# A change to a kernel

A Trainium2 kernel in raw Bass. Each change is traced through the code before it is run; then its result is given, and at the end why.

## The inputs

From the reference program:

~~~python
kernel_name = 'mk_perceiver_d2_seqx_r8_4eccc6'
~~~

The reference program's inputs, by name, type and shape:

~~~text
x: float32 [8, 32, 256]
ctx_2048: float32 [8, 512, 256]
mask_BxS2_bk0: bool [8, 512]
L0_attn_norm_w: float32 [256]
L0_attn_norm_b: float32 [256]
L0_attn_x_proj_w: float32 [256, 256]
L0_attn_dt_proj_w: float32 [256, 128]
L0_attn_dt_proj_b: float32 [256]
L0_attn_A_log: float32 [256, 64]
L0_attn_D_param: float32 [256]
L0_attn_out_proj_w: float32 [256, 256]
L0_ffn_gate_w: float32 [256, 64]
L0_ffn_bias: float32 [64]
L0_ffn_w_gate: float32 [64, 256, 96]
L0_ffn_w_up: float32 [64, 256, 96]
L0_ffn_w_down: float32 [64, 96, 256]
L0_ffn_ws_gate: float32 [256, 96]
L0_ffn_ws_up: float32 [256, 96]
L0_ffn_ws_down: float32 [96, 256]
L1_xattn_Wq: float32 [256, 256]
L1_xattn_bq: float32 [256]
L1_xattn_Wkv: float32 [256, 512]
L1_xattn_bkv: float32 [512]
L1_xattn_Wp: float32 [256, 256]
L1_xattn_bp: float32 [256]
L1_attn_W_in: float32 [1024, 256]
L1_attn_conv_w: float32 [512, 1, 4]
L1_attn_conv_b: float32 [512]
L1_attn_W_out: float32 [256, 512]
L1_attn_W_mlp1: float32 [1024, 256]
L1_attn_W_mlp2: float32 [256, 1024]
L1_ffn_gate_weight: float32 [16, 256]
L1_ffn_w_gate: float32 [16, 256, 176]
L1_ffn_w_up: float32 [16, 256, 176]
L1_ffn_w_down: float32 [16, 176, 256]
L1_ffn_ws_gate: float32 [256, 352]
L1_ffn_ws_up: float32 [256, 352]
L1_ffn_ws_down: float32 [352, 256]
~~~

## The kernel

This version passes the check below. Parts that the changes do not touch are left out, as marked.

~~~python
import concourse.bass as bass
from concourse import mybir
from contextlib import ExitStack
F32 = mybir.dt.float32
BF16 = mybir.dt.bfloat16
F16 = mybir.dt.float16
I16 = mybir.dt.int16
I32 = mybir.dt.int32
ALU = mybir.AluOpType
ACT = mybir.ActivationFunctionType
AX = mybir.AxisListType
ds = bass.ds
P = 128
B, L, D = 8, 32, 256
T = B * L
TC = T // P
KC = D // P
S = 512
# ... lines 19 to 25 left out
K_PARTS = 3
KPS = 2
# ... lines 28 to 30 left out
E0, K0, F0 = 64, 6, 96
G0, KG0 = 8, 4
CAP0 = 2 * (T * K0 // E0)
# ... lines 34 to 48 left out
        self.eng, self.sem, self.n = eng, sem, 0
# ... lines 50 to 100 left out
        nc.tensor.matmul(bank[:, 0:width * P].rearrange("p (a b) -> p a b", a=width), g["identb"][:, :], moving,
                         start=True, stop=True)
# ... lines 103 to 107 left out
        last = nc.tensor.matmul(out[:, j, :], g["onesb"][0:K_PARTS * 32, :], g["bias_rows"][:, cols], start=False, stop=True)
# ... lines 109 to 126 left out
    def sb(name, shape, dt=F32):
        return ctx.enter_context(nc.sbuf_tensor(name, shape, dt))
    def banks(name):
        return ctx.enter_context(nc.psum_tensor(name, [P, 8, 512], F32))
    def sem(name):
        return ctx.enter_context(nc.semaphore(name))
# ... lines 133 to 135 left out
    g["ident"] = sb("ident", [P, P])
    g["identb"] = sb("ident_bf16", [P, P], BF16)
    g["ones"] = sb("ones", [P, P])
    g["onesb"] = sb("ones_bf16", [P, P], BF16)
    g["before"] = sb("before_bf16", [P, P], BF16)
# ... lines 141 to 157 left out
def xattn0_stage(nc, d, g):
    ctx, sb, banks, sem = scope(nc)
    x, ident, identb = g["x"], g["ident"], g["identb"]
    with ctx:
# ... lines 162 to 175 left out
        ps = banks("a_psum")
# ... lines 177 to 202 left out
        with nc.Block() as block:
# ... lines 204 to 234 left out
            def _(dve):
                step = Steps(dve, chain)
                dve.wait_ge(bkv_in, 16)
                for q in range(K_PARTS):
                    src = ([bkv] + bias_rest)[q]
# ... lines 240 to 336 left out
def scan_stage(nc, d, g):
    ctx, sb, banks, sem = scope(nc)
    x, ident = g["x"], g["ident"]
    DCH = D // P
    NT = 4
# ... lines 342 to 346 left out
    with ctx:
# ... lines 348 to 369 left out
        ps = banks("b_psum")
# ... lines 371 to 405 left out
        out_psum = sem("b_out_psum")
# ... lines 407 to 419 left out
        with nc.Block() as block:
            @block.sync
            def _(sp):
# ... lines 423 to 429 left out
                src = d["c_scratch"].rearrange("(g n) t -> g (n t)", n=NT)
                for q in range(4):
                    part = slice(q * TILES // 4, (q + 1) * TILES // 4)
                    sp.dma_start(cb[:, part, :], src[part, :].partition_broadcast(P)).then_inc(cb_in, 16)
# ... lines 434 to 454 left out
            def _(dve):
# ... lines 456 to 473 left out
                nc.vector.tensor_scalar(sp_u, sp_e, 1.0, None, ALU.add).then_inc(spu_ready, 1)
# ... lines 475 to 485 left out
                nc.vector.tensor_tensor(dtT[:, :, :], sp_d, sp_relu, ALU.add).then_inc(dt_ready, 1)
# ... lines 487 to 492 left out
                def scan(m):
# ... lines 494 to 497 left out
                    nc.vector.tensor_tensor_scan(h[s][:, :], dA[s % 2][:, :], ps[:, 2 * (s % 2):2 * (s % 2) + 2, :]
                                                 .rearrange("p a b -> p (a b)"), 0.0, ALU.mult, ALU.add).then_inc(h_ready, 1)
                def pair(m, s):
                    dve.wait_ge(hc_ready, m + 1)
                    hv = h[s][:, :].rearrange("p (t n q) -> p t n q", t=TC, n=NT)
                    nc.vector.tensor_tensor(hv[:, :, 0:NT // 2], hv[:, :, 0:NT // 2], hv[:, :, NT // 2:NT],
                                            ALU.add).then_inc(pair_ready, 1)
# ... lines 505 to 512 left out
                dve.wait_ge(out_psum, 1)
                step(nc.vector.tensor_tensor(x[:, :, :], x[:, :, :], ps[:, 6:8, 0:D], ALU.add))
            @block.scalar
            def _(act):
# ... lines 517 to 541 left out
                def decay(c, n, m, s):
                    act.wait_ge(h_ready, m + (UN - 1))
                    out = dA[s % 2][:, :].rearrange("p (t n b l) -> p t n b l", t=TC, n=NT, l=L)
                    src = dtT[:, c, :].rearrange("p (t b l) -> p t b l", t=TC, l=L)[:, :, :, 1:L]
# ... lines 546 to 550 left out
                    if m == TILES + UN:
                        act.wait_ge(y_psum, 1)
                        nc.scalar.activation(yT[:, 0, :], ps[:, 4, 0:T], ACT.Copy).then_inc(yT_ready, 1)
                tiles_of(decay)
            @block.tensor
            def _(pe):
# ... lines 557 to 559 left out
                transpose_tokens(nc, ps[:, 1, :], z, ident).then_inc(zT_psum, 1)
# ... lines 561 to 587 left out
                for c in range(DCH):
                    last = nc.tensor.matmul(ps[:, 4 + c, 0:T], ident[:, :], zDT[:, c, :], start=True, stop=False,
                                            skip_group_check=True)
# ... lines 591 to 608 left out
                def sum_states(c, n, m, s):
# ... lines 610 to 616 left out
                    for j in range(NT // 2):
                        last = nc.tensor.matmul(ps[:, 4 + c, 0:T], ident[:, :], hv[:, j], start=False, stop=False,
                                                skip_group_check=True)
                    last.then_inc(y_added, 1)
                    if n == TILES - 1:
                        nc.tensor.matmul(ps[:, 4 + c, 0:T], g["zeros"][:, :], zDT[:, c, :], start=False, stop=True,
                                         skip_group_check=True).then_inc(y_psum, 1)
# ... lines 624 to 626 left out
                project(1).then_inc(out_psum, 1)
# ... lines 628 to 633 left out
def route1(nc, dve, step, r, sem_exp):
# ... lines 635 to 643 left out
    nc.vector.tensor_tensor(r.w[:, :, :], r.sel[:, :, :], r.ext[:, :, 0:E1], ALU.mult).then_inc(r.w_ready, 1)
class Space:
    pass
GRP = 4
NGRP = E0 // GRP
PAIRS = GRP // 2
SLOTS = GRP * CAP0
HALF = P // 2
# ... lines 652 to 655 left out
SPLIT_AT = 4
FAR = 4096.0
def load_experts0(sp, g, d, grp, s):
    sp.dma_start(g["w0"][s][:, 0:WGU0], d["w0gu"][grp]).then_inc(g["w0_in"][s], 16)
    sp.dma_start(g["w0"][s][0:F0, WGU0:SLOT0], d["w0dn"][grp]).then_inc(g["w0_in"][s], 16)
def route0(nc, step, r, sem_sel):
    step(nc.vector.tensor_tensor(r.ext[:, :, 0:E0], r.scores[:, :, :],
                                 r.bias[:, :].unsqueeze(1).to_broadcast([P, TC, E0]), ALU.add))
    per = E0 // G0
# ... lines 665 to 668 left out
    step(nc.vector.tensor_tensor(r.gext[:, :, 0:G0], r.m8[:, :, :, 0], r.m8[:, :, :, 1], ALU.add))
# ... lines 670 to 673 left out
    step(nc.vector.tensor_scalar(r.gneg[:, :, :], r.gmask[:, :, :], NEG, -NEG, ALU.mult, ALU.add))
    e4 = r.ext[:, :, 0:E0].rearrange("p t (q e) -> p t q e", q=G0)
    step(nc.vector.tensor_tensor(e4, e4, r.gmask[:, :, :].unsqueeze(3).to_broadcast([P, TC, G0, per]), ALU.mult))
    step(nc.vector.tensor_tensor(e4, e4, r.gneg[:, :, :].unsqueeze(3).to_broadcast([P, TC, G0, per]), ALU.add))
# ... lines 678 to 680 left out
    nc.vector.tensor_tensor(r.selb[:, :, :], r.rep[:, :, 0:E0], r.ext[:, :, 0:E0], ALU.not_equal).then_inc(sem_sel, 1)
    step(nc.vector.tensor_tensor(r.sel[:, :, :], r.rep[:, :, 0:E0], r.ext[:, :, 0:E0], ALU.not_equal))
    step(nc.vector.tensor_scalar(r.pos[:, :, :], r.sel[:, :, :], -FAR, FAR, ALU.mult, ALU.add))
def weigh0(nc, step, r, sem_w):
    step(nc.vector.tensor_tensor(r.w[:, :, :], r.sel[:, :, :], r.scores[:, :, :], ALU.mult))
    step(nc.vector.tensor_reduce(r.sum[:, :], r.w[:, :, :], AX.X, ALU.add))
    step(nc.vector.reciprocal(r.sum[:, :], r.sum[:, :]))
# ... lines 688 to 693 stand in the diff
    def sem(name):
        g["spent_late"].append(new_sem(name))
        return g["spent_late"][-1]
    x, ident = g["x"], g["ident"]
    XT, GU, AT, ST, OUT, ACC = range(6)
    with ctx:
        gate_w = sb("c_gate_w", [P, KC, E0])
        xn = sb("c_xn", [P, TC, D])
        xnT = sb("c_xnT", [P, KC, T])
        xp = [sb(f"c_xn_part{q}", [P, TC, D], BF16) for q in range(3)]
# ... lines 704 to 717 stand in the diff
        r = Space()
        r.scores = sb("c_scores", [P, TC, E0])
        r.ext = sb("c_ext", [P, TC, E0 + 8 - K0])
        r.rep = sb("c_rep", [P, TC, E0 + 8 - K0])
        r.sel = sb("c_sel", [P, TC, E0])
        r.selb = sb("c_selb", [P, TC, E0], BF16)
        r.w = sb("c_w", [P, TC, E0])
        r.pos = sb("c_pos", [P, TC, E0])
        r.top = sb("c_top", [P, TC, 8])
        r.sum = sb("c_sum", [P, TC])
        r.bias = sb("c_bias", [P, E0])
# ... lines 729 to 737 left out
        scale = sb("c_scale", [P, KPS * H])
        rscale = sb("c_rscale", [P, KPS * H])
        rest = g["early_rest"]
        ps = banks("c_psum")
        acc = [ps[:, ACC, t * D:(t + 1) * D] for t in range(TC)]
# ... lines 743 to 749 stand in the diff
        early_banks = [ps[:, 6 + s, :] for s in range(2)]
        kq_ready = sem("c_kq_ready")
        part0_ready = sem("c_part0_ready")
        krest_ready = sem("c_krest_ready")
        part1_ready = sem("c_part1_ready")
# ... lines 755 to 757 left out
        pads_ready = sem("c_pads_ready")
# ... lines 759 to 762 left out
        part_ready = sem("c_part_ready")
        rest_ready = sem("c_rest_ready")
# ... lines 765 to 768 left out
        shared_a_ready = sem("c_shared_a_ready")
        shared_aT_done = sem("c_shared_aT_done")
        shared_aT_ready = sem("c_shared_aT_ready")
        sel_ready = sem("c_sel_ready")
        w_ready = sem("c_w_ready")
# ... lines 774 to 780 stand in the diff
        silu_ready = sem("c_silu_ready")
        a_ready = sem("c_a_ready")
        aT_done = sem("c_aT_done")
        aT_ready = sem("c_aT_ready")
# ... lines 785 to 791 stand in the diff
            @block.sync
            def _(sp):
                sp.dma_start(gate_w[:, :, :], d["gatec"]).then_inc(small_in, 16)
                sp.dma_start(r.bias[:, :], d["bias0"]).then_inc(small_in, 16)
                load_context(sp, d, g, EARLY_PROJECTED - 1)
# ... lines 797 to 802 left out
                for grp in range(4, NGRP):
                    sp.wait_ge(down_done, grp - 3)
                    load_experts0(sp, g, d, grp, grp % 4)
            @block.gpsimd
            def _(pool):
                nc.gpsimd.memset(r.ext[:, :, E0:], NEG).then_inc(pads_ready, 1)
                nc.gpsimd.memset(r.gext[:, :, G0:], NEG).then_inc(pads_ready, 1)
# ... lines 810 to 817 stand in the diff
                pool.wait_ge(part_ready, 2)
                pool.wait_ge(rest_ready, 1)
                nc.gpsimd.tensor_tensor(xp[2][:, :, :], xr[:, :, :], xp[1][:, :, :], ALU.subtract).then_inc(part_ready, 1)
                for spent in g["spent"]:
# ... lines 822 to 836 stand in the diff
                        nc.gpsimd.tensor_tensor(rest[m % 2][:, :, :], g["early_k"][m][:, :, :], g["early_parts"][m][:, 0],
                                                ALU.subtract).then_inc(krest_ready, 1)
                    if at == 1 and 0 <= m < EARLY_PROJECTED:
                        pool.wait_ge(part1_ready, m + 1)
                        pool.wait_ge(krest_ready, m + 1)
                        nc.gpsimd.tensor_tensor(g["early_parts"][m][:, 2], rest[m % 2][:, :, :], g["early_parts"][m][:, 1],
                                                ALU.subtract).then_inc(g["early_split"], 1)
                pool.wait_ge(g["early_split"], EARLY_PROJECTED)
            @block.vector
            def _(dve):
                step = Steps(dve, chain)
                ln.vector(dve, step, xn, x, xn_ready)
                dve.wait_ge(pads_ready, 2)
                dve.wait_ge(small_in, 32)
                dve.wait_ge(scores_ready, 1)
                route0(nc, step, r, sel_ready)
                dve.wait_ge(count_done, 1)
                nc.vector.tensor_tensor(r.pos[:, :, :], r.pos[:, :, :], count_psum, ALU.add).then_inc(pos_ready, 1)
                dve.wait_ge(pos_ready, 1)
# ... lines 856 to 884 stand in the diff
                    axes = [P, KPS * H, HD]
                    if at == 0:
                        dve.wait_ge(g["early_read"], len(FIRST_HALVES) + len(SECOND_HALVES))
                        step(nc.vector.tensor_reduce(am[:, :], k3, AX.X, ALU.max, apply_absolute_value=True))
                        step(nc.vector.tensor_scalar(scale[:, :], am[:, :], 1.0 / 127.0, 1e-8, ALU.mult, ALU.max))
                        step(nc.vector.reciprocal(rscale[:, :], scale[:, :]))
                    else:
                        step(nc.vector.tensor_tensor(i3, k3, rscale[:, :].unsqueeze(2).to_broadcast(axes), ALU.mult))
                        nc.vector.tensor_tensor(k3, i3, scale[:, :].unsqueeze(2).to_broadcast(axes), ALU.mult).then_inc(kq_ready, 1)
                        dve.wait_ge(kq_ready, m + 1)
                def values_max(q):
                    cols = slice(q * D // 4, (q + 1) * D // 4)
# ... lines 897 to 902 stand in the diff
                                        ps[:, GU, 0:TC * GU0].rearrange("p (t f) -> p t f", t=TC)[:, :, F0:], ALU.mult)\
# ... lines 904 to 918 stand in the diff
                    elif 0 <= it - QUANTIZE_AT - 2 * EARLY_PROJECTED < 4:
                        values_max(it - QUANTIZE_AT - 2 * EARLY_PROJECTED)
                dve.wait_ge(added, NGRP)
                step(nc.vector.tensor_tensor(x[:, :, :], x[:, :, :], ps[:, ACC, :].rearrange("p (t c) -> p t c", t=TC), ALU.add))
            @block.scalar
            def _(act):
# ... lines 925 to 929 left out
                nc.scalar.activation(xnT[:, :, :], ps[:, OUT, :].rearrange("p (k t) -> p k t", k=KC),
                                     ACT.Copy).then_inc(xnT_ready, 1)
# ... lines 932 to 934 left out
                nc.scalar.activation(xp[0][:, :, :], xn[:, :, :], ACT.Copy).then_inc(part_ready, 1)
                act.preload_act_table(ACT.Silu)
                act.wait_ge(rest_ready, 1)
                nc.scalar.activation(xp[1][:, :, :], xr[:, :, :], ACT.Copy).then_inc(part_ready, 1)
                keep_half(nc, act, g, 7, early_banks[1])
                keep_half(nc, act, g, 8, early_banks[0])
                act.wait_ge(shared_done, 1)
# ... lines 942 to 948 stand in the diff
                        act.wait_ge(gu_done, grp - 1)
                    nc.scalar.activation(xT[grp % 2][:, :, 0:SLOTS], xt_psum, ACT.Copy).then_inc(xT_ready, 1)
# ... lines 951 to 963 stand in the diff
                def split1(m):
                    act.wait_ge(krest_ready, m + 1)
                    nc.scalar.activation(g["early_parts"][m][:, 1], rest[m % 2][:, :, :], ACT.Copy).then_inc(part1_ready, 1)
                for it in range(NGRP + 4):
                    if it < NGRP:
                        keep_gathered(it)
                    if it == 0:
# ... lines 971 to 980 stand in the diff
                    if at == 1 and 0 <= m < EARLY_PROJECTED:
                        split1(m)
            @block.tensor
            def _(pe):
# ... lines 985 to 995 left out
                transpose_tokens(nc, ps[:, OUT, :], xn, ident).then_inc(xnT_done, 1)
# ... lines 997 to 1009 left out
                for t in range(TC):
                    for u, part in ((0, gate_s), (1, up_s)):
                        at = t * GU0 + u * F0
# ... lines 1013 to 1016 left out
                nc.tensor.matmul(ps[:, ACC, :].rearrange("p (a b) -> p a b", a=4), g["zeros"][:, :],
                                 g["zeros"][:, :].unsqueeze(1).to_broadcast([P, 4, P]), start=True, stop=False,
                                 skip_group_check=True)
# ... lines 1020 to 1023 left out
                    last = nc.tensor.matmul(count_psum[:, t, :], g["before"][:, :], r.selb[:, t, :], start=(t == 0), stop=True)
                last.then_inc(count_done, 1)
                pe.wait_ge(part_ready, 3)
                pe.wait_ge(pos_ready, 1)
                def turn_shared():
                    pe.wait_ge(shared_a_ready, 1)
                    for t in range(TC):
                        last = nc.tensor.transpose(at_psum[:, t, :], shared_a[:, t, :], ident[:, :])
                    last.then_inc(shared_aT_done, 1)
                def down_shared():
                    pe.wait_ge(shared_aT_ready, 1)
                    for t in range(TC):
                        nc.tensor.matmul(acc[t], shared_aT[:, t, :], down_s, start=False, stop=False, skip_group_check=True)
                def gather(grp):
                    pe.wait_ge(pick_ready, grp + 1)
                    if grp >= 1:
                        pe.wait_ge(xT_ready, grp)
# ... lines 1041 to 1055 stand in the diff
                            for h in range(2):
                                e = 2 * q + h
                                last = nc.tensor.matmul(gu_psum[h * HALF:(h + 1) * HALF, q, :],
                                                        xT[grp % 2][:, k, e * CAP0:e * CAP0 + HALF], w[:, k, e, :],
# ... lines 1060 to 1066 stand in the diff
                        pe.wait_ge(shared_aT_ready, 1)
                    for q in range(PAIRS):
# ... lines 1069 to 1087 stand in the diff
                            last = nc.tensor.matmul(out_psum[h * HALF:(h + 1) * HALF, q, :],
                                                    aT[grp % 2][:, q, h * HALF:(h + 1) * HALF], w[:, 2 * q + h, :],
                                                    start=True, stop=True, skip_group_check=True)
# ... lines 1091 to 1102 stand in the diff
                        gather(it)
# ... lines 1104 to 1116 stand in the diff
                        add_back(it - 4)
def moe1_stage(nc, d, g):
    ctx, sb, banks, sem = scope(nc)
    x, ident, identb = g["x"], g["ident"], g["identb"]
    PARTS = K_PARTS * 32
    LAG = 2
    with ctx:
# ... lines 1124 to 1126 left out
        silu = [sb(f"f_silu{s}", [P, T]) for s in range(2)]
        prod = [sb(f"f_prod{s}", [P, T]) for s in range(2)]
        a = [sb(f"f_a{s}", [P, T]) for s in range(3)]
        wparts = sb("f_w_parts", [P, TC, PARTS], BF16)
        wrest = [sb(f"f_w_rest{q}", [P, TC, E1]) for q in range(K_PARTS - 1)]
# ... lines 1132 to 1143 left out
        ps = banks("f_psum")
# ... lines 1145 to 1148 left out
        acc = [ps[:, 6 + t, 0:D] for t in range(TC)]
# ... lines 1150 to 1153 left out
        pads_ready = sem("f_pads_ready")
# ... lines 1155 to 1158 left out
        r.w_ready = sem("f_w_ready")
        score_ready = sem("f_score_ready")
        max_ready = sem("f_max_ready")
        wpart_ready = sem("f_wpart_ready")
        wrest_ready = sem("f_wrest_ready")
# ... lines 1164 to 1169 left out
        a_ready = sem("f_a_ready")
        down_done = sem("f_down_done")
        acc_done = sem("f_acc_done")
        with nc.Block() as block:
# ... lines 1174 to 1177 left out
            def _(pool):
                nc.gpsimd.memset(r.ext[:, :, E1:], NEG).then_inc(pads_ready, 1)
                nc.gpsimd.memset(wparts[:, :, :], 0.0).then_inc(pads_ready, 1)
            @block.vector
            def _(dve):
# ... lines 1183 to 1185 left out
                def multiply(c):
                    dve.wait_ge(silu_ready, c + 1)
                    if c < SHARED1:
                        nc.vector.tensor_tensor(a[c % 3][:, :], silu[c % 2][:, :], up_psum[c % 2], ALU.mult).then_inc(a_ready, 1)
# ... lines 1190 to 1192 left out
                def weigh(c):
                    dve.wait_ge(prod_ready, c - SHARED1 + 1)
                    dve.wait_ge(spread_ready, c - SHARED1 + 1)
                    dve.wait_ge(down_done, c - 2)
                    nc.vector.tensor_tensor(a[c % 3][:, :], prod[c % 2][:, :], w_psum[c % 2], ALU.mult).then_inc(a_ready, 1)
                def split_weights():
                    for q in range(K_PARTS):
                        src = ([r.w] + wrest)[q][:, :, :]
                        own = wparts[:, :, 32 * q:32 * q + E1]
                        if q == 0:
                            dve.wait_ge(r.w_ready, 1)
                        else:
                            dve.wait_ge(wrest_ready, q)
                        nc.vector.tensor_copy(own, src).then_inc(wpart_ready, 1)
                        if q < K_PARTS - 1:
                            dve.wait_ge(wpart_ready, q + 1)
                            nc.vector.tensor_tensor(wrest[q][:, :, :], src, own, ALU.subtract).then_inc(wrest_ready, 1)
                dve.wait_ge(pads_ready, 2)
# ... lines 1211 to 1221 left out
            def _(act):
                ln.scalar(act)
                act.wait_ge(xnT_psum, 1)
                nc.scalar.activation(xnT[:, :, :], ps[:, 6, :].rearrange("p (k t) -> p k t", k=KC),
                                     ACT.Copy).then_inc(xnT_ready, 1)
# ... lines 1227 to 1230 left out
                for c in range(CHUNKS1):
                    act.wait_ge(gu_ready, c + 1)
                    if 2 <= c < SHARED1 + 2:
                        act.wait_ge(a_ready, c - 1)
                    elif c >= SHARED1 + 2:
                        act.wait_ge(prod_ready, c - SHARED1 - 1)
                    nc.scalar.activation(silu[c % 2][:, :], gate_psum[c % 2], ACT.Silu).then_inc(silu_ready, 1)
                    if c == SHARED1 - 1:
                        act.wait_ge(wT_done, 1)
                        nc.scalar.activation(wT[:, :], wT_psum, ACT.Copy).then_inc(wT_ready, 1)
            @block.tensor
            def _(pe):
                keep_warm(nc, g, ps[:, 7, :], 14)
                pe.wait_ge(xn_ready, 1)
                transpose_tokens(nc, ps[:, 6, :], xn, ident).then_inc(xnT_psum, 1)
# ... lines 1246 to 1252 left out
                def gate_up(c):
                    if c % LOAD1 == 0:
                        pe.wait_ge(g["w1_in"][c // LOAD1], 16)
                    if 2 <= c < SHARED1 + 2:
                        pe.wait_ge(a_ready, c - 1)
                    elif c >= SHARED1 + 2:
                        pe.wait_ge(prod_ready, c - SHARED1 - 1)
                    for u, out in ((0, gate_psum), (1, up_psum)):
                        for k in range(KC):
                            at = (u * KC + k) * P
# ... lines 1263 to 1265 left out
                def spread(c):
                    if c == SHARED1:
                        pe.wait_ge(wT_ready, 1)
                        pe.wait_ge(g["owner_ready"], K_PARTS + 1)
                    if c >= SHARED1 + 2:
                        pe.wait_ge(a_ready, c - 1)
                    nc.tensor.matmul(w_psum[c % 2], g["owner"][:, c - SHARED1, :], wT[:, :], start=True,
                                     stop=True).then_inc(spread_ready, 1)
                def turn_weights():
                    pe.wait_ge(wpart_ready, K_PARTS)
# ... lines 1276 to 1278 left out
                def down(c):
                    pe.wait_ge(a_ready, c + 1)
# ... lines 1281 to 1285 left out
                    if c < CHUNKS1 - 1:
                        last.then_inc(down_done, 1)
# ... lines 1288 to 1309 left out
PRODUCTS = ((0, 0), (0, 1), (0, 2), (1, 0), (1, 1), (2, 0))
# ... lines 1311 to 1340 left out
def load_keys(queue, d, dst, done, head, cols, rows=range(len(PRODUCTS))):
    parts = d["kT_scratch"].rearrange("(q c) n -> q c n", q=K_PARTS)
# ... lines 1343 to 1345 left out
def last_keys(queue, src, dst, done, head, rows=range(len(PRODUCTS))):
# ... lines 1347 to 1349 left out
def turn_queries(nc, g, flatb, heads):
    for n, hd in enumerate(heads):
        for t in range(TC):
            at = (n * TC + t) * P
# ... lines 1354 to 1362 left out
PART_SLOTS = 5
# ... lines 1364 to 1366 left out
def kv_stage(nc, d, g):
    ctx, sb, banks, sem = scope(nc)
    x, ident, identb = g["x"], g["ident"], g["identb"]
    STEPS = NKC // KPS
    KEYS = KPS * P
    FIRST = EARLY_PROJECTED
    with ctx:
# ... lines 1374 to 1378 left out
        parts = [sb(f"k_parts{s}", [P, K_PARTS, KPS, D], BF16) for s in range(PART_SLOTS)]
# ... lines 1380 to 1392 left out
        ps = banks("k_psum")
# ... lines 1394 to 1410 left out
        rest_ready = sem("k_rest_ready")
# ... lines 1412 to 1421 left out
        def slot(m):
# ... lines 1423 to 1428 left out
        def query_cols(part):
            rows = qs[:, :, :, 0:QROWS].rearrange("p t h (e j) -> p (t h) e j", j=len(PRODUCTS))
            own = [j for j, (pq, _) in enumerate(PRODUCTS) if pq == part]
            return rows[:, :, :, own[0]:own[-1] + 1]
        with nc.Block() as block:
# ... lines 1434 to 1444 left out
            def _(dve):
# ... lines 1446 to 1449 left out
                def quantize_keys(m):
# ... lines 1451 to 1460 left out
                    if nth(m) > 2:
                        dve.wait_ge(rest_ready, nth(m) - 2)
                    nc.vector.tensor_tensor(o3, i3, sc[:, :].unsqueeze(2).to_broadcast(axes), ALU.mult).then_inc(kq_ready, 1)
                axes = [P, TC * H, HD]
                f3, j3, q3 = (a[:, :, :].rearrange("p t (h e) -> p (t h) e", e=HD) for a in (qf, qi, qq))
                def project_queries():
                    dve.wait_ge(q_psum, 1)
                    nc.vector.scalar_tensor_tensor(qf[:, :, :], ps[:, 7, :].rearrange("p (t c) -> p t c", t=TC), HD ** -0.5,
                                                   bq[:, :].unsqueeze(1).to_broadcast([P, TC, D]), ALU.mult,
                                                   ALU.add).then_inc(q_read, 1)
# ... lines 1471 to 1584 left out
            def _(pe):
# ... lines 1586 to 1595 left out
                def turn(m):
                    src = g["early_parts"][m] if m < FIRST else parts[m % PART_SLOTS]
# ... lines 1598 to 1637 left out
def xattn1_stage(nc, d, g):
    ctx, sb, banks, sem = scope(nc)
    x, ident, identb = g["x"], g["ident"], g["identb"]
    QT = 4
    QUARTER = NK // QT
    CPQ = QUARTER // P
    APH = TC * QT
# ... lines 1645 to 1652 left out
    RING = tuple(j for j in BY_PE if j < 2) + ("values",) + tuple(j for j in BY_PE if j >= 2)
    TURN_BANK = 6
    with ctx:
# ... lines 1656 to 1679 left out
        back = sb("d_back_scale", [P, TC, D])
        oT = sb("d_oT", [P, KC, T])
        ps = banks("d_psum")
# ... lines 1683 to 1715 left out
        out_psum = sem("d_out_psum")
# ... lines 1717 to 1719 left out
        def quarter(m, j):
            slot = (m * APH + j) % 3
# ... lines 1722 to 1731 left out
        with nc.Block() as block:
# ... lines 1733 to 1930 left out
            def _(pe):
                pe.sem_inc(av_done, 2)
                def scores(m, j):
# ... lines 1934 to 1942 left out
                    for b in range(QUARTER // 512):
                        at = f * QUARTER + b * 512
# ... lines 1945 to 1947 left out
                def bank_free(m, use):
                    at = m * len(RING) + RING.index(use) - 2
                    while at >= 0:
                        back, before = at // len(RING), RING[at % len(RING)]
# ... lines 1952 to 2029 left out
def conv_stage(nc, d, g):
    ctx, sb, banks, sem = scope(nc)
    x, ident = g["x"], g["ident"]
    EC = INNER // P
    MC = MLP // P
    with ctx:
# ... lines 2036 to 2052 left out
        ps = banks("e_psum")
# ... lines 2054 to 2067 left out
        out_psum = sem("e_out_psum")
# ... lines 2069 to 2073 left out
        with nc.Block() as block:
            @block.sync
            def _(sp):
                for dst, name in ((conv, "conv"), (w_out, "w_outT"), (mlp1, "mlp1T"), (mlp2, "mlp2T")):
                    sp.dma_start(dst[:], d[name]).then_inc(weights_in, 16)
                for n in range(CHUNKS1 // LOAD1):
                    own = slice(n * LOAD1, (n + 1) * LOAD1)
# ... lines 2081 to 2086 left out
            def _(dve):
# ... lines 2088 to 2095 left out
                def convolve(c):
# ... lines 2097 to 2099 left out
                    acc = xc[:, c, :].rearrange("p (b l) -> p b l", l=L)
                    src = xz(c).rearrange("p (b l) -> p b l", l=L)
# ... lines 2102 to 2126 left out
            def _(act):
# ... lines 2128 to 2155 left out
                for q in range(K_PARTS):
                    rows_ = slice(32 * q, 32 * q + 32)
# ... lines 2158 to 2202 left out
    ctx, sb, banks, sem = scope(nc)
# ... lines 2204 to 2211 left out
    ctx, sb, banks, sem = scope(nc)
# ... lines 2213 to 2228 left out
def kernel(**inputs):
# ... lines 2230 to 2259 left out
    def units(name):
        def columns(w):
            own = np.pad(i[f"L1_ffn_ws_{w}"], ((0, 0), (0, SHARED1 * P - i[f"L1_ffn_ws_{w}"].shape[1])))
            a = np.concatenate([own, i[name + w].transpose(1, 0, 2).reshape(D, E1 * F1)], axis=1)
            return a.reshape(KC, P, CHUNKS1, P).transpose(1, 2, 0, 3).reshape(P, CHUNKS1, KC * P)
        own = np.pad(i["L1_ffn_ws_down"], ((0, SHARED1 * P - i["L1_ffn_ws_down"].shape[0]), (0, 0)))
# ... lines 2266 to 2294 left out
    d["c_scratch"] = nc.dram_tensor("c_scratch", (N, T), F32).ap()
    d["kT_scratch"] = nc.dram_tensor("kT_scratch", (3, D, NK), BF16).ap()
# ... lines 2297 to 2299 left out
~~~

## The check

Each version is built for the chip and then run in the instruction-level simulator with its race detector on. The run must end, and the outputs must be finite and agree with the reference within bounds. A version can fail by a data race, a semaphore race, a deadlock, NaN or inf, wrong values, a read of memory that it has not written, or a refusal by the build. The simulator fills memory that was never written with NaN and refuses most reads of bytes that still belong to an earlier tile.

## Change 1, to the kernel above

~~~diff
--- before.py
+++ after.py
@@ -688,6 +688,16 @@
     step(nc.vector.tensor_scalar(r.sum[:, :], r.sum[:, :], SCALE0, None, ALU.mult))
     nc.vector.tensor_tensor(r.w[:, :, :], r.w[:, :, :], r.sum[:, :].unsqueeze(2).to_broadcast([P, TC, E0]),
                             ALU.mult).then_inc(sem_w, 1)
+def split_weights(nc, dve, w, parts, rests, part_ready, rest_ready):
+    for q in range(K_PARTS):
+        src = ([w] + rests)[q]
+        if q:
+            dve.wait_ge(rest_ready, q)
+        nc.vector.tensor_copy(parts[q], src).then_inc(part_ready, 1)
+        if q < K_PARTS - 1:
+            dve.wait_ge(part_ready, q + 1)
+            nc.vector.tensor_tensor(rests[q], src, parts[q], ALU.subtract).then_inc(rest_ready, 1)
+BACKS = 5
 def moe0_stage(nc, d, g):
     ctx, sb, banks, new_sem = scope(nc)
     g["spent_late"] = []
@@ -704,14 +714,17 @@
         xr = sb("c_xn_rest", [P, TC, D])
         slot_i = sb("c_slot_i", [P, CAP0], I32)
         slot = sb("c_slot", [P, CAP0])
-        pick = [sb(f"c_pick{s}", [P, TC, GRP, CAP0], BF16) for s in range(3)]
-        pickw = [sb(f"c_pick_weighed{s}", [P, TC, GRP, HALF]) for s in range(2)]
+        pick = [sb(f"c_pick{s}", [P, TC, GRP, HALF], BF16) for s in range(3)]
         xT = [sb(f"c_gatheredT{s}", [P, KC, SLOTS + HALF - CAP0]) for s in range(2)]
         silu = [sb(f"c_silu{s}", [P, PAIRS, F0]) for s in range(2)]
         a = [sb(f"c_a{s}", [P, PAIRS, F0]) for s in range(2)]
         aT = [sb(f"c_aT{s}", [F0, PAIRS, P]) for s in range(2)]
-        back = [sb(f"c_back{s}", [P, PAIRS, T]) for s in range(3)]
-        out = [sb(f"c_out{s}", [P, PAIRS, D]) for s in range(2)]
+        back = [sb(f"c_back{s}", [P, PAIRS, T], BF16) for s in range(BACKS)]
+        out = [sb(f"c_out_parts{s}", [P, K_PARTS, PAIRS, D], BF16) for s in range(2)]
+        out_rest = [sb(f"c_out_rest{s}", [P, PAIRS, D]) for s in range(2)]
+        wparts = sb("c_w_parts", [P, TC, E0, K_PARTS], BF16)
+        wrest = [sb(f"c_w_rest{q}", [P, TC, E0]) for q in range(K_PARTS - 1)]
+        wslot = [sb(f"c_w_slot{s}", [P, PAIRS]) for s in range(2)]
         shared_silu = sb("c_shared_silu", [P, TC, F0])
         shared_a = sb("c_shared_a", [P, TC, F0])
         shared_aT = sb("c_shared_aT", [F0, TC, P])
@@ -743,7 +756,8 @@
         xt_psum = ps[:, XT, 0:KC * SLOTS].rearrange("p (k s) -> p k s", k=KC)
         gu_psum = ps[:, GU, 0:PAIRS * GU0].rearrange("p (q f) -> p q f", q=PAIRS)
         at_psum = ps[0:F0, AT, 0:PAIRS * P].rearrange("p (q s) -> p q s", q=PAIRS)
-        st_psum = ps[:, ST, :].rearrange("p (q t) -> p q t", q=PAIRS)
+        st_psum = ps[:, ST, 0:T].bitcast(BF16).rearrange("p (q t) -> p q t", q=PAIRS)
+        ws_psum = ps[:, ST, T:T + 2 * PAIRS * K_PARTS].rearrange("p (q h n) -> p q h n", q=PAIRS, n=K_PARTS)
         out_psum = ps[:, OUT, :].rearrange("p (q c) -> p q c", q=PAIRS)
         logits_psum = ps[:, ST, 0:TC * E0].rearrange("p (t e) -> p t e", t=TC)
         count_psum = ps[:, XT, 0:TC * E0].rearrange("p (t e) -> p t e", t=TC)
@@ -774,7 +788,9 @@
         count_done = sem("c_count_done")
         pos_ready = sem("c_pos_ready")
         pick_ready = sem("c_pick_ready")
-        pickw_ready = sem("c_pickw_ready")
+        wpart_ready = sem("c_wpart_ready")
+        wrest_ready = sem("c_wrest_ready")
+        wslot_ready = sem("c_wslot_ready")
         gather_done = sem("c_gather_done")
         xT_ready = sem("c_xT_ready")
         gu_done = sem("c_gu_done")
@@ -785,7 +801,10 @@
         back_done = sem("c_back_done")
         back_ready = sem("c_back_ready")
         down_done = sem("c_down_done")
-        out_ready = sem("c_out_ready")
+        out0_ready = sem("c_out0_ready")
+        out_rest_ready = sem("c_out_rest_ready")
+        out1_ready = sem("c_out1_ready")
+        out2_ready = sem("c_out2_ready")
         added = sem("c_added")
         consts = g["const_sem"]
         with nc.Block() as block:
@@ -810,8 +829,9 @@
                 nc.gpsimd.iota(slot_i[:, :], [[1, CAP0]], base=0, channel_multiplier=0).then_inc(slots_ready, 1)
                 pool.wait_ge(slots_ready, 1)
                 nc.gpsimd.tensor_copy(slot[:, :], slot_i[:, :]).then_inc(slots_ready, 1)
+                for s in range(3):
+                    nc.gpsimd.memset(pick[s][:, :, :, CAP0:], 0.0).then_inc(pads_ready, 1)
                 for s in range(2):
-                    nc.gpsimd.memset(pickw[s][:, :, :, CAP0:], 0.0).then_inc(pads_ready, 1)
                     nc.gpsimd.memset(xT[s][:, :, SLOTS:], 0.0).then_inc(pads_ready, 1)
                 pool.wait_ge(part_ready, 1)
                 nc.gpsimd.tensor_tensor(xr[:, :, :], xn[:, :, :], xp[0][:, :, :], ALU.subtract).then_inc(rest_ready, 1)
@@ -822,15 +842,14 @@
                     pool.sem_clear(spent)
                 pool.wait_ge(g["early_read"], len(FIRST_HALVES))
                 nc.gpsimd.tensor_copy(g["v"][:, 0:2 * KPS, :], g["early_v"]).then_inc(g["early_v_copied"], 1)
-                pool.wait_ge(w_ready, 1)
-                for grp in range(NGRP):
-                    pool.wait_ge(pick_ready, grp + 1)
-                    if grp >= 2:
-                        pool.wait_ge(back_done, grp - 1)
-                    nc.gpsimd.tensor_tensor(pickw[grp % 2][:, :, :, 0:CAP0], pick[grp % 3][:, :, :, :],
-                                            r.w[:, :, grp * GRP:(grp + 1) * GRP].unsqueeze(3).to_broadcast([P, TC, GRP, CAP0]),
-                                            ALU.mult).then_inc(pickw_ready, 1)
-                    m, at = divmod(grp - SPLIT_AT, 2)
+                def split_out2(grp):
+                    s = grp % 2
+                    pool.wait_ge(out1_ready, grp + 1)
+                    nc.gpsimd.tensor_tensor(out[s][:, 2], out_rest[s][:, :, :], out[s][:, 1], ALU.subtract).then_inc(out2_ready, 1)
+                for it in range(NGRP + 4):
+                    if it >= 4:
+                        split_out2(it - 4)
+                    m, at = divmod(it - SPLIT_AT, 2)
                     if at == 0 and 0 <= m < EARLY_PROJECTED:
                         pool.wait_ge(part0_ready, m + 1)
                         pool.wait_ge(kq_ready, m + 1)
@@ -856,29 +875,35 @@
                 dve.wait_ge(slots_ready, 2)
                 def choose(grp):
                     if grp >= 3:
-                        dve.wait_ge(gather_done, grp - 2)
-                        dve.wait_ge(pickw_ready, grp - 2)
+                        dve.wait_ge(back_done, grp - 2)
                     for t in range(TC):
                         last = nc.vector.tensor_tensor(
-                            pick[grp % 3][:, t, :, :], slot[:, :].unsqueeze(1).to_broadcast([P, GRP, CAP0]),
+                            pick[grp % 3][:, t, :, 0:CAP0], slot[:, :].unsqueeze(1).to_broadcast([P, GRP, CAP0]),
                             r.pos[:, t, grp * GRP:(grp + 1) * GRP].unsqueeze(2).to_broadcast([P, GRP, CAP0]), ALU.is_equal)
                     last.then_inc(pick_ready, 1)
                 def multiply(grp):
                     dve.wait_ge(silu_ready, grp + 1)
                     if grp >= 2:
                         dve.wait_ge(aT_done, grp - 1)
-                    nc.vector.tensor_tensor(a[grp % 2][:, :, :], silu[grp % 2][:, :, :], gu_psum[:, :, F0:],
-                                            ALU.mult).then_inc(a_ready, 1)
+                    dve.wait_ge(wslot_ready, 2 * grp + 2)
+                    for q in range(PAIRS):
+                        nc.vector.scalar_tensor_tensor(a[grp % 2][:, q, :], silu[grp % 2][:, q, :], wslot[grp % 2][:, q:q + 1],
+                                                       gu_psum[:, q, F0:], ALU.mult, ALU.mult).then_inc(a_ready, 1)
                 def keep_back(grp):
                     dve.wait_ge(back_done, grp + 1)
-                    if grp >= 3:
-                        dve.wait_ge(added, grp - 2)
-                    nc.vector.tensor_copy(back[grp % 3][:, :, :], st_psum).then_inc(back_ready, 1)
-                def keep_out(grp):
-                    dve.wait_ge(down_done, grp + 1)
+                    if grp >= BACKS:
+                        dve.wait_ge(added, grp - BACKS + 1)
+                    nc.vector.tensor_copy(back[grp % BACKS][:, :, :], st_psum).then_inc(back_ready, 1)
+                    for h in range(2):
+                        rows_ = slice(h * HALF, (h + 1) * HALF)
+                        nc.vector.tensor_reduce(wslot[grp % 2][rows_, :], ws_psum[rows_, :, h, :], AX.X,
+                                                ALU.add).then_inc(wslot_ready, 1)
+                def split_out(grp):
+                    s = grp % 2
+                    dve.wait_ge(out0_ready, grp + 1)
                     if grp >= 2:
-                        dve.wait_ge(added, grp - 1)
-                    nc.vector.tensor_copy(out[grp % 2][:, :, :], out_psum).then_inc(out_ready, 1)
+                        dve.wait_ge(out2_ready, grp - 1)
+                    nc.vector.tensor_tensor(out_rest[s][:, :, :], out_psum, out[s][:, 0], ALU.subtract).then_inc(out_rest_ready, 1)
                 def quantize_keys(m, at):
                     k3 = g["early_k"][m][:, :, :].rearrange("p c (h e) -> p (c h) e", e=HD)
                     i3 = ki[:, :, :].rearrange("p c (h e) -> p (c h) e", e=HD)
@@ -897,6 +922,7 @@
                     dve.wait_ge(g["early_v_copied"], 1)
                     step(nc.vector.tensor_reduce(g["vam"][:, cols], g["v"][:, 0:EARLY_PROJECTED * KPS, cols]
                                                  .rearrange("p c n -> p n c"), AX.X, ALU.max, apply_absolute_value=True))
+                dve.wait_ge(pads_ready, 7)
                 choose(0)
                 dve.wait_ge(shared_silu_ready, 1)
                 nc.vector.tensor_tensor(shared_a[:, :, :], shared_silu[:, :, :],
@@ -904,15 +930,18 @@
                   .then_inc(shared_a_ready, 1)
                 choose(1)
                 weigh0(nc, step, r, w_ready)
+                dve.wait_ge(w_ready, 1)
+                split_weights(nc, dve, r.w[:, :, :], [wparts[:, :, :, q] for q in range(K_PARTS)],
+                              [rest_[:, :, :] for rest_ in wrest], wpart_ready, wrest_ready)
                 for it in range(NGRP + 4):
                     if it + 2 < NGRP:
                         choose(it + 2)
+                    if it < NGRP:
+                        keep_back(it)
                     if 1 <= it <= NGRP:
                         multiply(it - 1)
-                    if 2 <= it <= NGRP + 1:
-                        keep_back(it - 2)
                     if 3 <= it <= NGRP + 2:
-                        keep_out(it - 3)
+                        split_out(it - 3)
                     m, at = divmod(it - QUANTIZE_AT, 2)
                     if 0 <= m < EARLY_PROJECTED:
                         quantize_keys(m, at)
@@ -942,7 +971,7 @@
                 nc.scalar.activation(shared_silu[:, :, :],
                                      ps[:, GU, 0:TC * GU0].rearrange("p (t f) -> p t f", t=TC)[:, :, 0:F0],
                                      ACT.Silu).then_inc(shared_silu_ready, 1)
-                act.wait_ge(pads_ready, 6)
+                act.wait_ge(pads_ready, 7)
                 def keep_gathered(grp):
                     act.wait_ge(gather_done, grp + 1)
                     if grp >= 2:
@@ -951,13 +980,21 @@
                 def gate(grp):
                     act.wait_ge(gu_done, grp + 1)
                     if grp >= 2:
-                        act.wait_ge(a_ready, grp - 1)
+                        act.wait_ge(a_ready, 2 * grp - 2)
                     nc.scalar.activation(silu[grp % 2][:, :, :], gu_psum[:, :, 0:F0], ACT.Silu).then_inc(silu_ready, 1)
                 def keep_aT(grp):
                     act.wait_ge(aT_done, grp + 1)
                     if grp >= 2:
                         act.wait_ge(down_done, grp - 1)
                     nc.scalar.activation(aT[grp % 2][:, :, :], at_psum, ACT.Copy).then_inc(aT_ready, 1)
+                def split_out0(grp):
+                    act.wait_ge(down_done, grp + 1)
+                    if grp >= 2:
+                        act.wait_ge(added, grp - 1)
+                    nc.scalar.activation(out[grp % 2][:, 0], out_psum, ACT.Copy).then_inc(out0_ready, 1)
+                def split_out1(grp):
+                    act.wait_ge(out_rest_ready, grp + 1)
+                    nc.scalar.activation(out[grp % 2][:, 1], out_rest[grp % 2][:, :, :], ACT.Copy).then_inc(out1_ready, 1)
                 def split0(m):
                     act.wait_ge(kq_ready, m + 1)
                     nc.scalar.activation(g["early_parts"][m][:, 0], g["early_k"][m][:, :, :], ACT.Copy).then_inc(part0_ready, 1)
@@ -971,10 +1008,14 @@
                         act.wait_ge(shared_aT_done, 1)
                         nc.scalar.activation(shared_aT[:, :, :], at_psum, ACT.Copy).then_inc(shared_aT_ready, 1)
                         keep_half(nc, act, g, 9, early_banks[1])
+                    if it >= 4:
+                        split_out1(it - 4)
                     if 1 <= it <= NGRP:
                         gate(it - 1)
                     if 2 <= it <= NGRP + 1:
                         keep_aT(it - 2)
+                    if 3 <= it <= NGRP + 2:
+                        split_out0(it - 3)
                     m, at = divmod(it - SPLIT_AT, 2)
                     if at == 0 and 0 <= m < EARLY_PROJECTED:
                         split0(m)
@@ -1041,15 +1082,15 @@
                     for k in range(KC):
                         for t in range(TC):
                             for q in range(3):
-                                last = nc.tensor.matmul(xt_psum[:, k, :], xp[q][:, t, k * P:(k + 1) * P],
-                                                        pick[grp % 3][:, t, :, :].rearrange("p e s -> p (e s)"),
+                                last = nc.tensor.matmul(xt_psum[:, k, :].rearrange("p (e s) -> p e s", s=CAP0),
+                                                        xp[q][:, t, k * P:(k + 1) * P], pick[grp % 3][:, t, :, 0:CAP0],
                                                         start=(t == 0 and q == 0), stop=(t == TC - 1 and q == 2))
                     last.then_inc(gather_done, 1)
                 def gate_up(grp):
                     pe.wait_ge(g["w0_in"][grp % 4], 32 * (grp // 4 + 1))
                     pe.wait_ge(xT_ready, grp + 1)
                     if grp >= 1:
-                        pe.wait_ge(a_ready, grp)
+                        pe.wait_ge(a_ready, 2 * grp)
                     w = g["w0"][grp % 4][:, 0:WGU0].rearrange("p (k e f) -> p k e f", k=KC, e=GRP)
                     for q in range(PAIRS):
                         for k in range(KC):
@@ -1060,7 +1101,7 @@
                                                         start=(k == 0), stop=(k == KC - 1), skip_group_check=True)
                     last.then_inc(gu_done, 1)
                 def turn(grp):
-                    pe.wait_ge(a_ready, grp + 1)
+                    pe.wait_ge(a_ready, 2 * grp + 2)
                     if grp >= 1:
                         pe.wait_ge(aT_ready, grp)
                     else:
@@ -1069,19 +1110,23 @@
                         last = nc.tensor.transpose(at_psum[:, q, :], a[grp % 2][:, q, :], ident[:, :])
                     last.then_inc(aT_done, 1)
                 def turn_back(grp):
-                    pe.wait_ge(pickw_ready, grp + 1)
-                    if grp >= 1:
-                        pe.wait_ge(back_ready, grp)
+                    if grp == 0:
+                        pe.wait_ge(wpart_ready, K_PARTS)
+                    else:
+                        pe.wait_ge(wslot_ready, 2 * grp)
                     for q in range(PAIRS):
                         for t in range(TC):
-                            last = nc.tensor.transpose(st_psum[:, q, t * P:(t + 1) * P],
-                                                       pickw[grp % 2][:, t, 2 * q:2 * q + 2, :].rearrange("p e s -> p (e s)"),
-                                                       ident[:, :])
+                            pair = pick[grp % 3][:, t, 2 * q:2 * q + 2, :].rearrange("p e s -> p (e s)")
+                            nc.tensor.transpose(st_psum[:, q, t * P:(t + 1) * P], pair, g["identb"][:, :])
+                            own = slice(grp * GRP + 2 * q, grp * GRP + 2 * q + 2)
+                            last = nc.tensor.matmul(ws_psum[:, q].rearrange("p h n -> p (h n)"), pair,
+                                                    wparts[:, t, own, :].rearrange("p h n -> p (h n)"), start=(t == 0),
+                                                    stop=(t == TC - 1), skip_group_check=True)
                     last.then_inc(back_done, 1)
                 def down(grp):
                     pe.wait_ge(aT_ready, grp + 1)
                     if grp >= 1:
-                        pe.wait_ge(out_ready, grp)
+                        pe.wait_ge(out_rest_ready, grp)
                     w = g["w0"][grp % 4][0:F0, WGU0:SLOT0].rearrange("p (e c) -> p e c", e=GRP)
                     for q in range(PAIRS):
                         for h in range(2):
@@ -1091,12 +1136,13 @@
                     last.then_inc(down_done, 1)
                 def add_back(grp):
                     pe.wait_ge(back_ready, grp + 1)
-                    pe.wait_ge(out_ready, grp + 1)
+                    pe.wait_ge(out2_ready, grp + 1)
                     for q in range(PAIRS):
                         for t in range(TC):
-                            last = nc.tensor.matmul(acc[t], back[grp % 3][:, q, t * P:(t + 1) * P], out[grp % 2][:, q, :],
-                                                    start=False, stop=(grp == NGRP - 1 and q == PAIRS - 1),
-                                                    skip_group_check=True)
+                            for n in range(K_PARTS):
+                                last = nc.tensor.matmul(acc[t], back[grp % BACKS][:, q, t * P:(t + 1) * P], out[grp % 2][:, n, q, :],
+                                                        start=False, skip_group_check=True,
+                                                        stop=(grp == NGRP - 1 and q == PAIRS - 1 and n == K_PARTS - 1))
                     last.then_inc(added, 1)
                 for it in range(NGRP + 4):
                     if it < NGRP:
@@ -1104,13 +1150,14 @@
                     if it == 0:
                         turn_shared()
                         project_second(9)
+                    if it < NGRP:
+                        turn_back(it)
                     if 1 <= it <= NGRP:
                         gate_up(it - 1)
                     if it == 1:
                         down_shared()
                     if 2 <= it <= NGRP + 1:
                         turn(it - 2)
-                        turn_back(it - 2)
                     if 3 <= it <= NGRP + 2:
                         down(it - 3)
                     if 4 <= it <= NGRP + 3:
~~~

### Trace

1. Hunks in order.
 - `split_weights`, `BACKS = 5`: w becomes three bf16 parts, with `wpart_ready`/`wrest_ready`.
 - Buffers: `pick` grows to HALF columns; `pickw` is removed; `back` becomes bf16 x5; `out` becomes bf16 parts; `out_rest`, `wparts`, `wrest`, `wslot` are new.
 - PSUM: `st_psum` is a bf16 view of ST columns 0..255; `ws_psum` is ST columns 256..267.
 - Semaphores: `pickw_ready` and `out_ready` go; `wslot_ready`, `out0_ready`, `out_rest_ready`, `out1_ready`, `out2_ready` come.
 - Pool: three pick-pad memsets; the pickw loop becomes `split_out2`.
 - Vector: `choose`, `multiply` (two instructions), `keep_back` (copy plus two reduces), `split_out`; waits for 7 pads.
 - Scalar: `a_ready` counts double; `split_out0`, `split_out1`.
 - Tensor: `gather` views, `turn_back` with bf16 transposes and weight matmuls, `down`, `add_back` over three parts, `turn_back(it)` moved earlier.

2. Constants: CAP0 = 2*(256*6//64) = 48, SLOTS = 192, HALF = 64, PAIRS = 2, T = 256, TC = 2. Space per partition for the changed buffers: before 2304 + 4096 + 6144 + 4096 = 16640 bytes; after 3072 + 5120 + 6144 + 4096 + 768 + 1024 + 16 = 20240. Growth is 3600 bytes; the full total cannot be formed from the printed lines.

3. Are all pad columns written before use? `pads_ready` receives 2 (ext, gext), then 3 picks, then 2 xT, which is 7. Vector waits 7 before `choose(0)`, and pick[...,0:48] is written there, so `pair` reads 64 columns per expert, all initialised. Scalar also waits 7 before touching xT. The count agrees.

4. Slot reuse of pick: `choose(3)` overwrites pick[0] after `back_done >= 1`. `turn_back(0)` follows `gather(0)` on the tensor queue, and matmuls complete in program order, so one wait covers both readers. The dropped `gather_done` and `pickw_ready` waits are accounted for.

5. Deadlock, first trips. `turn_back(0)` waits `wpart_ready` 3; Vector reaches `split_weights` after the shared product, `choose(1)` and `weigh0`, none of which needs `turn_back`. `turn_back(1)` waits `wslot_ready` 2, from `keep_back(0)` at it=0. `choose(3)` at it=1 needs `back_done` 1, already given.
 Middle: at it=3 `down(0)` gives `down_done`; Scalar gives `out0_ready`; Vector gives `out_rest_ready`. At it=4 Scalar's `split_out1(0)` and Pool's `split_out2(0)` release `add_back(0)`. `keep_back(5)` waits `added` 1, from it=4. `split_out0(2)` at it=5 also waits `added` 1.
 Last: NGRP = 16; at it=19 `split_out1(15)`, `split_out2(15)` and `add_back(15)` run, within NGRP + 4 = 20 trips. No cycle appears. QUANTIZE_AT is not shown; `kq_ready` is produced by Vector, whose group work comes ahead of Scalar's `split0` in each trip.

6. Double counting: `multiply(g)` leaves `a_ready` at 2g+2. `turn(g)` waits 2g+2, `gate_up(g)` waits 2g, `gate(g)` waits 2g-2 for silu slot g-2. These match. `wslot_ready` reaches 2g+2 after `keep_back(g)`, the value `multiply(g)` waits for. wslot[g%2] is overwritten by `keep_back(g+2)`, after `multiply(g)` in Vector's strict FIFO.

7. Bank sharing between engines. ST: Vector copies `st_psum` and then reduces `ws_psum`; the next `turn_back` waits for the second reduce, last of the three in the FIFO. OUT: Scalar reads, Vector reads after `out0_ready`, and `down` waits `out_rest_ready`. No overlap is found.

8. Operand legality. `scalar_tensor_tensor` takes silu from SBUF, wslot as a per-partition scalar, and one PSUM tensor. Pool works on `out_rest` and `out`, both SBUF. The transpose has bf16 input, bf16 identity and bf16 output; its runs are 128 elements, even and word-aligned, so each element lands at its own address. `ws_psum[:, q]` rearranges to 6 columns against wparts' 2*3 columns. The reduce takes rows 0..63 or 64..127 with the matching h. These fit.

9. Is the weight accumulation in `turn_back` sound in its bank? The lines are `nc.tensor.transpose(st_psum[:, q, t * P:(t + 1) * P], pair, ...)` followed by the matmul into `ws_psum` with `start=(t == 0)`. Both outputs lie in bank ST, over all 128 partitions, that is, all four quadrants.
 By hand for q=0. t=0: the transpose writes columns 0..63; the matmul with start=True clears the bank's bits and writes 256..261, setting those bits. t=1: the transpose writes columns 64..127 first, then the matmul arrives with start=False, meant to add.
 The Trainium skill, in PSUM — Partial Sum Buffer, states that a PE transpose of 1- or 2-byte elements clears the bank's bits as `first_mm` does, whatever its flag, and that a matmul without `first_mm` overwrites where the bit is clear. The second transpose therefore clears the bits of 256..261, and the t=1 matmul replaces the t=0 sum.

10. Could the loss be harmless? A slot's one in pick sits at a single token, in tile t=0 or t=1. For a slot holding a token of tile 0, the t=1 product is 0, and that 0 replaces its weight. The same happens for q=1 at columns 262..267, and in every group. q=1's transposes clear bits only, so q=0's t=1 data stays, still missing tile 0.
 `tensor_reduce` then gives wslot = 0 for those slots; `multiply` makes their rows of `a` zero, hence `out` zero, and `add_back` adds nothing for tokens 0..127. Everything stays finite and initialised. Half the tokens lose their routed expert output.

11. Might the group check refuse instead? The matmuls carry `skip_group_check=True`; the transposes do not, while the ws group is open in their bank. Whether that check looks at a transpose is not visible in the printed lines, so no refusal is established.

12. Remaining places: `gather` writes 4x48 columns, contiguous in total, as before. In `add_back` each of the three parts adds into `acc`, opened by the zeros matmul in bank ACC; no transpose targets that bank. `out` slot reuse is guarded by `added`. `split_weights` waits for each part and rest before reading it.

13. Weighing: synchronisation, pads and counts close. The interleaved bf16 transposes in ST break the ws accumulation on every schedule without raising an error. A refusal is only a possibility. The forecast is finite, wrong values.

Verdict before the run: it gives wrong values (chance of passing: 17 in 100).

### Result

The version failed with a data race.

~~~text
RaceCondition: Single-core race (core 0)
WRITE(c_w_slot0) without proper synchronization with prior op READ(c_w_slot0) which is DVE instruction #213, but this WRITE is only synchronized with DVE instructions through #212.
Prior Instruction I-1567 : DVE TensorScalarPtr wait:S[c_wslot_ready]>=2 out=[dt.float32@c_a0_set:[[192, 128], [1, 96]]] in=[dt.float32@c_silu0_set:[[192, 128], [1, 96]], dt.float32@c_w_slot0_set:[[2, 128], [1, 1]], dt.float32@c_psum_set+608:[[4096, 128], [1, 96]]] op0=AluOpType.mult reverse0=False op1=AluOpType.mult reverse1=False apply_transpose=False is_tensor_scalar_addr=False is_scalar_tensor_tensor=True is_tensor_tensor_scan=False negate_second_output=False  update:S[c_a_ready]++1
Current Instruction I-1574 : DVE TensorReduce out=[dt.float32@c_w_slot0_set:[[2, 64], [1, 2]]] in=[dt.float32@c_psum_set+1792:[[4096, 64], [6, 2], [1, 3]]] op=AluOpType.add axis=AxisListType.X  update:S[c_wslot_ready]++1
~~~

## Trying a fix

The message sets a write of `c_w_slot0` by the `TensorReduce` I-1574 against its read by I-1567, DVE #213, the second `scalar_tensor_tensor` of `multiply(0)`. The write is ordered only through #212. In trip 2 `keep_back(2)` refills `wslot[0]`, which `multiply(0)` read in trip 1. The new reduce waits for `back_done`, never for that read; program order on Vector is not completion. `multiply(g)` leaves `a_ready` at 2g + 2, so `keep_back(grp)` must wait for 2(grp - 2) + 2 = 2 * grp - 2. One wait there covers both halves and both slots. The other reused buffers printed have such waits. Steps 9 and 10 found a second fault, the bf16 transposes between the accumulating weight matmuls; all transposes of a group therefore go first.

~~~diff
--- before.py
+++ after.py
@@ -894,4 +894,6 @@
                     if grp >= BACKS:
                         dve.wait_ge(added, grp - BACKS + 1)
+                    if grp >= 2:
+                        dve.wait_ge(a_ready, 2 * grp - 2)
                     nc.vector.tensor_copy(back[grp % BACKS][:, :, :], st_psum).then_inc(back_ready, 1)
                     for h in range(2):
@@ -1119,4 +1121,7 @@
                             pair = pick[grp % 3][:, t, 2 * q:2 * q + 2, :].rearrange("p e s -> p (e s)")
                             nc.tensor.transpose(st_psum[:, q, t * P:(t + 1) * P], pair, g["identb"][:, :])
+                    for q in range(PAIRS):
+                        for t in range(TC):
+                            pair = pick[grp % 3][:, t, 2 * q:2 * q + 2, :].rearrange("p e s -> p (e s)")
                             own = slice(grp * GRP + 2 * q, grp * GRP + 2 * q + 2)
                             last = nc.tensor.matmul(ws_psum[:, q].rearrange("p h n -> p (h n)"), pair,
~~~

Before `keep_back(grp)` Vector has issued `multiply` through grp - 2, exactly 2 * grp - 2 increments, so the wait can be met and orders both reads before the refill. With the transposes first, each pair's t=0 matmul opens its sum and t=1 adds to it; the second pair's start clears only bits of a finished sum. No space is added. A further race or a dependency through left-out lines remains the main risk, but the printed counts close. Chance of passing: 84 in 100.

The patched version passed the check.

The pass confirms that waiting for `a_ready` at `2 * grp - 2` orders both reads before the refill, so it cures the race; the patched version was not run on a chip. One detail above is wrong: I-1567 reads `c_w_slot0` with no offset and PSUM at +608, which is column 96 of bank GU, so it is the first `scalar_tensor_tensor` of `multiply(0)`, with q=0, and not the second. The read with q=1 comes after it and has no wait either, so the count of two per group is still the right one. The wait stands before `tensor_copy` too, which needs no such order, and so gives up a little freedom there; it could stand just before the reduces. The reordering of the transposes was not tested alone, so the run does not prove that it was needed.

## Why change 1 failed

The deciding rule, from the message, is that Vector issue order does not order a read before a later write to the same bytes. `wslot` is new with the change; the `pickw` buffers that carried the weights before were refilled only after a wait for `back_done`. A chip is not settled: the Trainium skill calls the Vector queue strict FIFO on its PSUM page and, on its Vector page, measures a stale read-after-write between two consecutive Vector instructions with no semaphore. The case here is a write-after-read with other Vector instructions between.

The trace in hindsight. Step 6 failed: "wslot[g%2] is overwritten by `keep_back(g+2)`, after `multiply(g)` in Vector's strict FIFO." It took queue order as completion and named no wait. Following `back_done` 3 to `turn_back(2)`, then `wslot_ready` 4, and noting that `gate_up(1)` with its `a_ready` wait comes later, would have shown the gap. Step 13's claim that synchronisation closes falls with it, and the verdict named a different failure from the one reported.

Step 7's FIFO argument differs: `turn_back` does await a later Vector completion, and those waits stand in the patched version.

The fault of steps 9 and 10 has support in the Trainium skill's PSUM page, where a 2-byte transpose clears the bank's bits. No run shows its effect: the race stopped the failing version, and the patched version issues all four transposes before the weight matmuls. The byte sums of step 2 recount correctly.

To carry over. When a loop reuses a buffer, trace each rewrite back, directly or through other engines' waits, to a wait that counts an increment made by the last reader or, where that reader is a compute instruction, by a later compute instruction or an explicit drain of the reader's engine. Do so even where reader and writer are on the same engine. A later place in the Vector queue does not satisfy this checker.
